# A change to a kernel

A Trainium2 kernel in raw Bass. Each change is traced through the code before it is run; then its result is given, and at the end why.

## The inputs

From the reference program:

~~~python
kernel_name = 'mk_adj_resnorm_d1_adj_r2_350559'
_drawn_inputs = setup_inputs
def setup_inputs(seed: int=0):
    np.random.seed(seed)
    _w = jnp.asarray
    def _rec_inputs():
        import jax
        import jax.numpy as jnp
        _gk = jax.random.key(seed)
        x = -0.006082 + 1.001 * jax.random.normal(jax.random.fold_in(_gk, 1), (32, 256, 64), jnp.float32)
        _a = jax.random.bernoulli(jax.random.fold_in(_gk, 2), 0.0078125, (32, 256, 256))
        _a = jnp.logical_or(_a, jnp.swapaxes(_a, -1, -2))
        _a = jnp.logical_or(_a, jnp.eye(256, dtype=bool))
        _af = _a.astype(jnp.float32)
        _af = _af * jax.random.uniform(jax.random.fold_in(_gk, 3), (32, 256, 256), jnp.float32, 0.05, 4.42607)
        adj = _af
        return (x, adj)
    x, adj = _rec_inputs()
    def _L0_gnn_setup():
        import jax, jax.numpy as jnp
        import numpy as np
        key = jax.random.key(seed)
        ks = jax.random.split(key, 6)
        B, N, F, H, O = (2, 256, 64, 192, 64)
        x = jax.random.normal(ks[0], (B, N, F), dtype=jnp.float32)
        adj = jax.random.normal(ks[1], (B, N, N), dtype=jnp.float32)
        W1 = jax.random.normal(ks[2], (2 * F, H), dtype=jnp.float32) * (1.0 / np.sqrt(2 * F))
        b1 = jax.random.normal(ks[3], (H,), dtype=jnp.float32) * 0.02
        W2 = jax.random.normal(ks[4], (H, O), dtype=jnp.float32) * (1.0 / np.sqrt(H))
        b2 = jax.random.normal(ks[5], (O,), dtype=jnp.float32) * 0.02
        return {'x': x, 'adj': adj, 'W1': W1, 'b1': b1, 'W2': W2, 'b2': b2}
    _L0_gnn_all = _L0_gnn_setup()
    _L0_gnn_in = {k: v for k, v in _L0_gnn_all.items() if k in ('W1', 'b1', 'W2', 'b2')}
    del _L0_gnn_all
    return {'x': x, 'adj': adj, 'L0_gnn_W1': _L0_gnn_in['W1'], 'L0_gnn_b1': _L0_gnn_in['b1'], 'L0_gnn_W2': _L0_gnn_in['W2'], 'L0_gnn_b2': _L0_gnn_in['b2']}
def setup_inputs(seed=0):
    import zlib
    import numpy as np
    out = dict(_drawn_inputs(seed))
    spreads = {}
    factors = {'L0_gnn_b1': 3.735}
    for name, (base, spread) in spreads.items():
        noise = np.random.default_rng([zlib.crc32(name.encode()), seed]).standard_normal(out[name].shape)
        drawn = base * np.exp(spread * noise) if base else spread * noise
        out[name] = jnp.asarray(drawn.astype(out[name].dtype))
    for name, factor in factors.items():
        out[name] = (out[name] * factor).astype(out[name].dtype)
    return out
~~~

## The kernel

This version passes the check below. Parts that the changes do not touch are left out, as marked.

~~~python
from contextlib import ExitStack
import numpy as np
import concourse.bass as bass
from concourse import mybir
ALU = mybir.AluOpType
ACT = mybir.ActivationFunctionType
F32 = mybir.dt.float32
BF16 = mybir.dt.bfloat16
F16 = mybir.dt.float16
I32 = mybir.dt.int32
AX = mybir.AxisListType
GRAPHS, N, F, H, O = 32, 256, 64, 192, 64
EPS = 1e-5
P = 128
NT = N // P
PAIRS = GRAPHS // 2
HT = H - P
TILES = 2 * NT
X_CHUNKS = 4
TOP = 13
LEAST_BOUND = 2.0 ** -80
EXPONENT = 0x7F800000
BIAS, MANTISSA = 127, 23
MARK = 2 * N
SMALL, NSMALL = 16, 8
CAPS = [256, 256, 256, 224, 184, 128, 88, 48, 48] + [SMALL] * NSMALL
START = [sum(CAPS[:s]) for s in range(len(CAPS))]
COLS = sum(CAPS)
BIG_SLOTS = len(CAPS) - NSMALL
def slots_given(rank):
    return sum(c > rank for c in CAPS)
UNITS = [
# ... lines 33 to 44 left out
NU = len(UNITS)
BANKS = 3
# ... lines 47 to 51 left out
SHIFTS = [len(u[3]) for u in UNITS]
SHIFTS_BEFORE = [sum(SHIFTS[:u]) for u in range(NU + 1)]
ADDS_BEFORE = [sum(adds_of(i) for i in range(u)) for u in range(NU + 1)]
NSHIFT, NADD = SHIFTS_BEFORE[NU], ADDS_BEFORE[NU]
NHOT = BIG_SLOTS + 1
GENERAL_STEPS = 7
CONSTS = {}
# ... lines 59 to 68 left out
        before=(p < np.arange(P)[None, :]) + MARK * np.eye(P),
# ... lines 70 to 74 left out
    at = 0
# ... lines 76 to 79 left out
class Pair:
    def __init__(self, i, offset, general=False):
# ... lines 82 to 84 left out
        self.side = offset % 2
        self.data = 2 * i + offset
        self.general = general
        self.i, self.offset = i, offset
    def follows(self, k):
        return not isinstance(self.n, int) or self.n >= k
    def at(self, distance):
        return Pair(self.i, self.offset + distance, self.general)
def build(nc, x, xT, adj, w1, b1, w2, b2, consts, out):
# ... lines 94 to 97 left out
    with ExitStack() as ctx:
        def sb(name, shape, dt=F32):
            return ctx.enter_context(nc.sbuf_tensor(name, shape, dt))
        def bank(name):
            return ctx.enter_context(nc.psum_tensor(name, [P, 512], F32))
        def sem(name):
            return ctx.enter_context(nc.semaphore(name))
        def both(name, shape, dt=F32):
            return [sb(f"{name}{s}", shape, dt) for s in range(2)]
        cst = sb("cst", [P, consts.shape[1]])
        def const(name):
            at, n = CONSTS[name]
            return cst[:, at:at + n]
# ... lines 111 to 114 left out
        before = sb("before", [P, P], BF16)
# ... lines 116 to 140 left out
        w2ms, w2ts = sb("w2ms", [P, O]), sb("w2ts", [P, 2, O])
        adj_sb = both("adj_sb", [P, TILES, N])
        x_sb = both("x_sb", [P, TILES, F])
        xT_sb = both("xT_sb", [F, 2 * N])
        mask = both("mask", [P, TILES, N], BF16)
        deg = both("deg", [P, TILES])
        deg16 = both("deg16", [P, TILES], BF16)
        neg_key = sb("neg_key", [P, TILES])
        rank = sb("rank", [P, TILES])
        junk = sb("junk", [P, TILES, N], BF16)
        junk2 = sb("junk2", [P, TILES, N], BF16)
        perm = both("perm", [P, TILES, N], BF16)
        permT = sb("permT", [P, TILES, N])
        maskT = sb("maskT", [P, TILES, N], BF16)
        slotT = sb("slotT", [P, TILES, N], F16)
        hot = both("hot", [P, TILES, COLS], BF16)
        excess_junk = sb("excess_junk", [1, 2 * N])
        over = sb("over", [1, 1])
        over_sum = sb("over_sum", [1, 1])
        over_int = sb("over_int", [1, 1], I32)
        xb = both("xb", [P, TILES, F])
        db = sb("db", [P, TILES, F])
        xh = sb("xh", [P, TILES, F], BF16)
# ... lines 164 to 166 left out
        xs = sb("xs", [F, 2 * N])
        vh = both("vh", [P, TILES, H], F16)
        vl = both("vl", [P, TILES, H], F16)
        um = both("um", [P, 2, N])
        ut = both("ut", [P, N])
        sm = both("sm", [P, 2, N])
        st = both("st", [P, N])
        NTMP = 3
        tmp = [sb(f"tmp{i}", [P, 512]) for i in range(NTMP)]
# ... lines 176 to 188 left out
        bx0, bx1, bx2, bx3 = (bank(f"bx{i}") for i in range(4))
        by = bank("by")
# ... lines 191 to 205 left out
        perm_ready = sem("perm_ready")
# ... lines 207 to 211 left out
        over_ready = sem("over_ready")
# ... lines 213 to 220 left out
        sums_started = sem("sums_started")
# ... lines 222 to 226 left out
        permT_ready, permT_copied = sem("permT_ready"), sem("permT_copied")
        y_ready, y_copied = sem("y_ready"), sem("y_copied")
        z_ready, z_added = sem("z_ready"), sem("z_added")
# ... lines 230 to 237 left out
        def general_loop(eng, body, after=None):
            eng.wait_ge(over_all, 1)
            needed = eng.value_load(over_int[0:1, 0:1], min_val=0, max_val=GRAPHS * N * N)
            with eng.If(needed > 0):
                with eng.Fori(0, PAIRS // 2) as i:
                    for side in range(2):
                        pair = Pair(i, side, general=True)
                        eng.wait_ge(normed, pair.n)
                        body(pair)
                if after:
                    after()
# ... lines 249 to 266 left out
            def body(pair, first=False):
                load_adj(pair)
                load_xT(pair.at(-1))
                load_x(pair)
                if not first:
                    store(pair.at(-4))
# ... lines 273 to 312 left out
        def _(eng):
# ... lines 314 to 338 left out
            def count_over(pair):
                eng.wait_ge(over_ready, pair.n + 1)
                eng.wait_ge(over_added, pair.n + 1)
                eng.tensor_tensor(over_sum[:, :], over_sum[:, :], over[:, :], ALU.add).then_inc(over_added, 1)
            def scale(pair):
                eng.wait_ge(mean_ready, pair.n + 1)
                if pair.follows(1):
                    eng.wait_ge(normed, pair.n)
                eng.tensor_tensor(centred[:, :, :], z[:, :, :],
                                  mean[:, :].unsqueeze(2).broadcast_to([P, TILES, O]), ALU.subtract
                                  ).then_inc(centred_ready, 1)
                eng.wait_ge(rstd_ready, pair.n + 1)
                eng.wait_ge(centred_ready, pair.n + 1)
                if pair.follows(2):
                    eng.wait_ge(stored[pair.side], 16 * pair.half)
                eng.tensor_tensor(o_sb[pair.side][:, :, :], centred[:, :, :],
                                  rstd[:, :].unsqueeze(2).broadcast_to([P, TILES, O]), ALU.mult).then_inc(normed, 1)
            def body(pair, order=True, prepare=True, finish=True):
                if prepare:
                    residual(pair.at(1))
                if finish:
                    scale(pair.at(-1))
                if prepare and not pair.general:
                    count_over(pair.at(1))
                if prepare:
                    low_v(pair.at(1), 0)
                    low_v(pair.at(1), 1)
                if order:
                    split_x(pair.at(2))
            eng.wait_ge(weights_loaded, 16 * 9)
            body(Pair(0, -2), prepare=False, finish=False)
            body(Pair(0, -1), finish=False)
            body(Pair(0, 0), finish=False)
            body(Pair(0, 1))
            with eng.Fori(1, PAIRS // 2 - 1) as i:
                body(Pair(i, 0))
                body(Pair(i, 1))
            body(Pair(0, PAIRS - 2), order=False)
            body(Pair(0, PAIRS - 1), order=False, prepare=False)
            body(Pair(0, PAIRS), order=False, prepare=False)
            eng.wait_ge(over_added, PAIRS + 1)
            eng.tensor_copy(over_int[:, :], over_sum[:, :]).then_inc(over_all, 1)
            def general(pair):
                body(pair.at(-2), prepare=False, finish=False)
                body(pair.at(-1), order=False, finish=False)
                body(pair.at(1), order=False, prepare=False)
            general_loop(eng, general)
        @block.scalar
        def _(eng):
            eng.wait_ge(consts_loaded, 16)
            for to, name in ((ident, "ident"), (signs, "signs"), (tie_row, "tie_row"), (neg_given, "neg_given"),
                             (before, "before"), (small_marks, "small_marks")):
                eng.copy(to[:, :], const(name)).then_inc(consts_ready, 1)
            def degrees(pair):
                eng.wait_ge(masks_ready, pair.n + 1)
                if pair.follows(2):
                    eng.wait_ge(xb_ready, pair.n - 1)
                for c in range(TILES):
                    eng.activation(junk[:, c, :], mask[pair.side][:, c, :], ACT.Copy,
                                   accum_out=deg[pair.side][:, c:c + 1]).then_inc(degrees_ready, 1)
            def ranks(pair):
                eng.wait_ge(keys_ready, pair.n + 1)
                if pair.follows(1):
                    eng.wait_ge(perm_ready, pair.n)
                for c in range(TILES):
                    g = c // NT
                    last = eng.activation(junk2[:, c, :], bx0[:, g * N:g * N + N], ACT.Sign,
                                          bias=neg_key[:, c:c + 1], accum_out=rank[:, c:c + 1])
                last.then_inc(ranks_ready, 1)
            def high_x(pair):
                eng.wait_ge(x_loaded[pair.side], 16 * (pair.half + 1))
                if pair.follows(1):
                    eng.wait_ge(xs_ready, pair.n)
                eng.copy(xh[:, :, :], x_sb[pair.side][:, :, :]).then_inc(xh_ready, 1)
            def middle_x(pair):
                eng.wait_ge(xr_ready, pair.n + 1)
                eng.copy(xm[:, :, :], xr[:, :, :]).then_inc(xm_ready, 1)
            def copy_maskT(pair):
                for g, b in enumerate((bx1, bx2)):
                    eng.wait_ge(maskT_ready, 2 * pair.n + g + 1)
                    if pair.follows(1):
                        eng.wait_ge(slots_ready, 2 * (pair.n - 1) + g + 1)
                    eng.copy(maskT[:, g * NT:g * NT + NT, :].rearrange("p t r -> p (t r)"),
                             b[:, :]).then_inc(maskT_copied, 1)
            def copy_slots(pair):
                if not pair.general and pair.follows(1):
                    eng.wait_ge(hot_ready, NHOT * pair.n)
                for g, b in enumerate((bx0, bx1)):
                    eng.wait_ge(slots_ready, 2 * pair.n + g + 1)
                    eng.copy(slotT[:, g * NT:g * NT + NT, :].rearrange("p t r -> p (t r)"),
                             b[:, :]).then_inc(slots_copied, 1)
            def look_over(pair):
                eng.wait_ge(excess_ready, pair.n + 1)
                eng.wait_ge(over_added, pair.n + 1)
                eng.activation(excess_junk[:, :], bx3[0:1, :], ACT.Relu, accum_out=over[:, :]).then_inc(over_ready, 1)
            def copy_xs(pair):
                eng.wait_ge(xs_ready, pair.n + 1)
                if pair.follows(1):
                    eng.wait_ge(u_ready, 2 * pair.n)
                eng.copy(xs[:, :], bx2[0:F, :]).then_inc(xs_copied, 1)
            def copy_u(pair):
                if not pair.general and pair.follows(2):
                    eng.wait_ge(shifted, NSHIFT * (pair.n - 1))
                eng.wait_ge(u_ready, 2 * pair.n + 1)
                eng.activation(um[pair.side][:, :, :].rearrange("p g r -> p (g r)"), bx0[:, :], ACT.Identity,
                               bias=b1ms[:, 0:1]).then_inc(u_copied, 1)
                eng.wait_ge(u_ready, 2 * pair.n + 2)
                eng.activation(ut[pair.side][:, :], bx1[:, 0:N], ACT.Identity,
                               bias=b1ts[:, 0:1]).then_inc(u_copied, 1)
            def high_v(pair, g):
                eng.wait_ge(v_ready, 2 * pair.n + g + 1)
                if not pair.general and pair.follows(2):
                    eng.wait_ge(gathered, NU * (pair.n - 1))
                b = (bx2, bx1)[g]
                eng.copy(vh[pair.side][:, g * NT:g * NT + NT, :].rearrange("p t h -> p (t h)"),
                         b[:, 0:NT * H]).then_inc(vh_ready, 1)
                if pair.follows(1):
                    eng.wait_ge(vl_ready, 2 * (pair.n - 1) + g + 1)
                eng.copy(vf[:, g * NT:g * NT + NT, :].rearrange("p t h -> p (t h)"),
                         b[:, 0:NT * H]).then_inc(vf_ready, 1)
            def copy_permT(pair):
                eng.wait_ge(permT_ready, pair.n + 1)
                if pair.follows(1):
                    eng.wait_ge(z_ready, pair.n)
                eng.copy(permT[:, :, :].rearrange("p t n -> p (t n)"), bx3[:, :].bitcast(BF16)).then_inc(permT_copied, 1)
            def copy_y(pair):
                eng.wait_ge(y_ready, pair.n + 1)
                if pair.follows(1):
                    eng.wait_ge(z_ready, pair.n)
                eng.copy(y_sb[:, :, :].rearrange("p t o -> p (t o)"), by[:, 0:TILES * O]).then_inc(y_copied, 1)
            def deviation(pair):
                eng.wait_ge(moments_ready, 4 * (pair.n + 1))
                if pair.follows(1):
                    eng.wait_ge(rstd_ready, pair.n)
                eng.activation(std[:, :], spread[:, :], ACT.Sqrt, scale=1.0 / O,
                               bias=const("eps")).then_inc(std_ready, 1)
            def body(pair, order=True, prepare=True, turn=True, finish=True):
                new, old, second = pair.at(1), pair.at(-1), pair.at(2)
                if prepare:
                    copy_maskT(new)
                    if not pair.general:
                        look_over(new)
                    copy_slots(new)
                if finish:
                    copy_y(old)
                if order:
                    degrees(second)
                if prepare:
                    copy_xs(new)
                    copy_u(new)
                if finish:
                    deviation(old)
                if prepare:
                    high_v(new, 0)
                    high_v(new, 1)
                if order:
                    high_x(second)
                    ranks(second)
                    middle_x(second)
                if turn:
                    copy_permT(pair)
            body(Pair(0, -2), prepare=False, turn=False, finish=False)
            body(Pair(0, -1), turn=False, finish=False)
            body(Pair(0, 0), finish=False)
            body(Pair(0, 1))
            with eng.Fori(1, PAIRS // 2 - 1) as i:
                body(Pair(i, 0))
                body(Pair(i, 1))
            body(Pair(0, PAIRS - 2), order=False)
            body(Pair(0, PAIRS - 1), order=False, prepare=False)
            body(Pair(0, PAIRS), order=False, prepare=False, turn=False)
            def general(pair):
                body(pair.at(-2), prepare=False, turn=False, finish=False)
                body(pair.at(-1), order=False, turn=False, finish=False)
                body(pair, order=False, prepare=False, finish=False)
                body(pair.at(1), order=False, prepare=False, turn=False)
            general_loop(eng, general)
        @block.tensor
        def _(eng):
            eng.wait_ge(consts_ready, 7)
            def spread_bounds():
                eng.wait_ge(scale_step, X_CHUNKS + 1)
                eng.matmul(ring[0][:, 0:H], ones32[0:F, :], w_abs[:, :], start=True, stop=True).then_inc(w_sums_ready, 1)
                eng.wait_ge(scale_step, X_CHUNKS + 2)
                eng.matmul(ring[1][0:1, 0:P], x_max1[:, :], const("ident"), start=True, stop=True).then_inc(x_turned, 1)
                eng.wait_ge(scale_step, X_CHUNKS + 4)
                eng.matmul(ring[2][:, 0:1], ones32[0:1, :], x_top[:, :], start=True, stop=True).then_inc(x_top_spread, 1)
            def keys(pair):
                eng.wait_ge(degrees_copied, 2 * (pair.n + 1))
                if pair.follows(1):
                    eng.wait_ge(u_copied, 2 * pair.n)
                for c in range(TILES):
                    eng.matmul(bx0[:, c * P:c * P + P], deg16[pair.side][:, c:c + 1].to_broadcast([P, P]),
                               ident[:, :], start=True, stop=False)
                    last = eng.matmul(bx0[:, c * P:c * P + P], ones[0:1, :], tie_row[0:1, c * P:c * P + P],
                                      start=False, stop=True)
                last.then_inc(keys_ready, 1)
            def turn_masks(pair):
                eng.wait_ge(perm_ready, pair.n + 1)
                if pair.follows(1):
                    eng.wait_ge(vf_ready, 2 * pair.n)
                for g, b in enumerate((bx1, bx2)):
                    for k in range(NT):
                        for t in range(NT):
                            last = eng.matmul(b[:, k * N:k * N + N], mask[pair.side][:, g * NT + t, k * P:k * P + P],
                                              perm[pair.side][:, g * NT + t, :], start=(t == 0), stop=(t == NT - 1))
                    last.then_inc(maskT_ready, 1)
            def excesses(pair):
                if pair.general:
                    eng.wait_ge(permT_copied, pair.n)
                elif pair.follows(2):
                    eng.wait_ge(permT_copied, pair.n - 1)
                for g in range(2):
                    for t in range(NT):
                        last = eng.matmul(bx3[:, g * N:g * N + N],
                                          deg16[pair.side][:, g * NT + t:g * NT + t + 1].to_broadcast([P, P]),
                                          perm[pair.side][:, g * NT + t, :], start=(t == 0),
                                          stop=(pair.general and t == NT - 1))
                    if not pair.general:
                        last = eng.matmul(bx3[:, g * N:g * N + N], ones[0:1, :], neg_given[0:1, g * N:g * N + N],
                                          start=False, stop=True)
                last.then_inc(excess_ready, 1)
            def number_slots(pair):
                for g, b in enumerate((bx0, bx1)):
                    eng.wait_ge(maskT_copied, 2 * pair.n + g + 1)
                    eng.matmul(b[:, 0:N], before[:, :], maskT[:, g * NT, :], start=True, stop=True)
                    eng.matmul(b[:, N:2 * N], ones[:, :], maskT[:, g * NT, :], start=True, stop=False)
                    eng.matmul(b[:, N:2 * N], before[:, :], maskT[:, g * NT + 1, :], start=False,
                               stop=True).then_inc(slots_ready, 1)
            def sort_x(pair):
                eng.wait_ge(xl_ready, pair.n + 1)
                eng.wait_ge(maskT_copied, 2 * pair.n + 2)
                steps = [(t, part) for t in range(NT) for part in (xh, xm, xl)]
                for g in range(2):
                    for s, (t, part) in enumerate(steps):
                        last = eng.matmul(bx2[0:F, g * N:g * N + N], part[:, g * NT + t, :],
                                          perm[pair.side][:, g * NT + t, :], start=(s == 0),
                                          stop=(s == len(steps) - 1))
                last.then_inc(xs_ready, 1)
            def hidden_u(pair):
                if not pair.follows(1):
                    eng.wait_ge(weights_ready, 9)
                eng.wait_ge(xs_copied, pair.n + 1)
                eng.wait_ge(slots_copied, 2 * pair.n + 2)
                eng.matmul(bx0[:, :], w1ab[:, 0:P], xs[:, :], start=True, stop=True).then_inc(u_ready, 1)
                for g in range(2):
                    last = eng.matmul(bx1[g * HT:g * HT + HT, 0:N], w1ab[:, P:H], xs[:, g * N:g * N + N],
                                      start=True, stop=True, skip_group_check=True)
                last.then_inc(u_ready, 1)
            def hidden_v(pair, g):
                eng.wait_ge(xT_loaded[pair.side], 16 * (pair.half + 1))
                if g == 1:
                    eng.wait_ge(u_copied, 2 * (pair.n + 1))
                b = (bx2, bx1)[g]
                for t in range(NT):
                    last = eng.matmul(b[:, t * H:t * H + H], xT_sb[pair.side][:, (g * NT + t) * P:(g * NT + t + 1) * P],
                                      w1n[0:F, :], start=True, stop=True)
                last.then_inc(v_ready, 1)
            def turn_perm(pair, next_started=True):
                eng.wait_ge(perm_ready, pair.n + 1)
                eng.wait_ge(sums_started, 3 * (pair.n + (2 if next_started else 1)))
                if not pair.general:
                    eng.wait_ge(over_ready, pair.n + (2 if next_started else 1))
                to = bx3[:, :].bitcast(BF16)
                for g in range(2):
                    for r in range(NT):
                        for t in range(NT):
                            at = (g * NT + r) * N + t * P
                            last = eng.transpose(to[:, at:at + P], perm[pair.side][:, g * NT + t, r * P:r * P + P],
                                                 ident[:, :])
                last.then_inc(permT_ready, 1)
            def project(pair):
                if pair.general:
                    eng.wait_ge(general_step, (pair.data + 1) * (N * GENERAL_STEPS))
                else:
                    eng.wait_ge(added, NADD * (pair.n + 1))
                if pair.follows(1):
                    eng.wait_ge(z_added, pair.n)
                for g in range(2):
                    for r in range(NT):
                        to = by[:, (g * NT + r) * O:(g * NT + r + 1) * O]
                        cols = slice(r * P, r * P + P)
                        eng.matmul(to, sm[pair.side][:, g, cols], w2ms[:, :], start=True, stop=False)
                        last = eng.matmul(to, st[pair.side][:, cols], w2ts[:, g, :], start=False, stop=True)
                last.then_inc(y_ready, 1)
            def unsort_y(pair):
                eng.wait_ge(y_copied, pair.n + 1)
                eng.wait_ge(permT_copied, pair.n + 1)
                for g in range(2):
                    for t in range(NT):
                        at = TILES * O + (g * NT + t) * O
                        for r in range(NT):
                            last = eng.matmul(by[:, at:at + O], permT[:, g * NT + r, t * P:t * P + P],
                                              y_sb[:, g * NT + r, :], start=(r == 0), stop=(r == NT - 1))
                last.then_inc(z_ready, 1)
            def gather_into(side, b, tile, selection, n):
                steps = [(k, part) for k in range(NT) for part in (vh, vl)]
                if tile == "main":
                    for g in range(2):
                        for s, (k, part) in enumerate(steps):
                            last = eng.matmul(b[:, g * n:g * n + n], part[side][:, g * NT + k, 0:P],
                                              selection(g * NT + k), start=(s == 0), stop=(s == len(steps) - 1))
                else:
                    for s, (k, part) in enumerate(steps):
                        for g in range(2):
                            last = eng.matmul(b[g * HT:g * HT + HT, 0:n], part[side][:, g * NT + k, P:H],
                                              selection(g * NT + k), start=(s == 0), stop=(s == len(steps) - 1),
                                              skip_group_check=True)
                return last
            def gather(pair, unit):
                tile, s0, s1, _ = UNITS[unit]
                c0, n = unit_cols(unit)
                if unit == 0:
                    eng.wait_ge(vl_ready, 2 * (pair.n + 1))
                eng.wait_ge(hot_ready, NHOT * pair.n + min(s1, NHOT))
                if unit >= BANKS:
                    eng.wait_ge(shifted, NSHIFT * pair.n + SHIFTS_BEFORE[unit - BANKS + 1])
                else:
                    before_it = max(u for u in range(NU) if u % BANKS == unit)
                    if pair.follows(1):
                        eng.wait_ge(shifted, NSHIFT * (pair.n - 1) + SHIFTS_BEFORE[before_it + 1])
                b = ring[unit % BANKS]
                gather_into(pair.side, b, tile, lambda c: hot[pair.side][:, c, c0:c0 + n], n).then_inc(gathered, 1)
            def prepare_all(pair):
                turn_masks(pair)
                excesses(pair)
                number_slots(pair)
                sort_x(pair)
                if not pair.follows(1):
                    spread_bounds()
                hidden_u(pair)
                hidden_v(pair, 0)
                hidden_v(pair, 1)
            def body(pair, order=True, prepare=True, finish=True):
                new, old, second = pair.at(1), pair.at(-1), pair.at(2)
                gather(pair, 0)
                if prepare:
                    turn_masks(new)
                gather(pair, 1)
                if prepare:
                    excesses(new)
                gather(pair, 2)
                if prepare:
                    number_slots(new)
                if finish:
                    project(old)
                gather(pair, 3)
                if prepare:
                    sort_x(new)
                gather(pair, 4)
                if finish:
                    unsort_y(old)
                gather(pair, 5)
                if prepare:
                    hidden_u(new)
                gather(pair, 6)
                if prepare:
                    hidden_v(new, 0)
                gather(pair, 7)
                if prepare:
                    hidden_v(new, 1)
                if order:
                    keys(second)
                gather(pair, 8)
                gather(pair, 9)
                turn_perm(pair, next_started=prepare)
                gather(pair, 10)
            keys(Pair(0, 0))
            prepare_all(Pair(0, 0))
            keys(Pair(0, 1))
            body(Pair(0, 0), finish=False)
            body(Pair(0, 1))
            with eng.Fori(1, PAIRS // 2 - 1) as i:
                body(Pair(i, 0))
                body(Pair(i, 1))
            body(Pair(0, PAIRS - 2), order=False)
            body(Pair(0, PAIRS - 1), order=False, prepare=False)
            project(Pair(0, PAIRS - 1))
            unsort_y(Pair(0, PAIRS - 1))
            def general(pair):
                keys(pair)
                prepare_all(pair)
                with eng.Fori(0, N) as s:
                    eng.wait_ge(vl_ready, 2 * (pair.n + 1))
                    eng.wait_ge(general_hot, pair.data * N + s + 1)
                    gather_into(pair.side, ring[0], "main", lambda c: hot[0][:, c, 0:N], N)
                    gather_into(pair.side, ring[1], "tail", lambda c: hot[0][:, c, 0:N], N
                                ).then_inc(general_gathered, 1)
                project(pair)
                turn_perm(pair, next_started=False)
                unsort_y(pair)
            general_loop(eng, general)
        @block.vector
        def _(eng):
            eng.memset(over_sum[:, :], 0.0).then_inc(over_added, 1)
            for half in range(2):
                other = slice((1 - half) * HT, (2 - half) * HT)
                eng.memset(w2t[other, half, :], 0.0).then_inc(weights_ready, 1)
            eng.memset(ones[:, :], 1.0).then_inc(consts_ready, 1)
            eng.memset(ones32[:, :], 1.0).then_inc(weights_ready, 1)
            eng.wait_ge(consts_ready, 7)
            def masks(pair):
                eng.wait_ge(adj_loaded[pair.side], 16 * (pair.half + 1))
                if pair.follows(2):
                    eng.wait_ge(excess_ready, pair.n - 1)
                eng.tensor_scalar(mask[pair.side][:, :, :], adj_sb[pair.side][:, :, :], 0.0, None,
                                  ALU.is_gt).then_inc(masks_ready, 1)
            def degree_keys(pair):
                eng.wait_ge(degrees_ready, TILES * (pair.n + 1))
                eng.tensor_copy(deg16[pair.side][:, :], deg[pair.side][:, :]).then_inc(degrees_copied, 1)
                if pair.follows(1):
                    eng.wait_ge(ranks_ready, pair.n)
                eng.scalar_tensor_tensor(out=neg_key[:, :], in0=deg[pair.side][:, :], scalar=-1.0,
                                         in1=const("neg_tie_col"), op0=ALU.mult,
                                         op1=ALU.add).then_inc(degrees_copied, 1)
            def permutation(pair):
                eng.wait_ge(ranks_ready, pair.n + 1)
                if pair.follows(2):
                    eng.wait_ge(permT_ready, pair.n - 1)
                for c in range(TILES):
                    last = eng.tensor_scalar(perm[pair.side][:, c, :], signs[:, :], rank[:, c:c + 1], None,
                                             ALU.is_equal)
                last.then_inc(perm_ready, 1)
            def scale_weights():
                eng.wait_ge(weights_loaded, 16 * 9)
                eng.scalar_tensor_tensor(out=w_abs[:, :], in0=w1b[:, :], scalar=-1.0, in1=w1b[:, :],
                                         op0=ALU.mult, op1=ALU.max).then_inc(scale_step, 1)
                for c in range(X_CHUNKS):
                    eng.wait_ge(x_all_loaded[c], 16)
                    eng.tensor_reduce(x_max[:, c:c + 1], x_all[:, c, :], AX.X, ALU.max,
                                      apply_absolute_value=True).then_inc(scale_step, 1)
                eng.wait_ge(scale_step, X_CHUNKS + 1)
                eng.tensor_reduce(x_max1[:, :], x_max[:, :], AX.X, ALU.max).then_inc(scale_step, 1)
# ... lines 772 to 799 left out
            def start_sums(pair):
                eng.wait_ge(u_copied, 2 * (pair.n + 1))
                eng.wait_ge(excess_ready, pair.n + 1)
                if not pair.general:
                    eng.wait_ge(over_ready, pair.n + 1)
                if pair.follows(2):
                    eng.wait_ge(y_ready, pair.n - 1)
                side = pair.side
                if pair.general:
                    eng.memset(sm[side][:, :, :], 0.0).then_inc(sums_started, 2)
                    eng.memset(st[side][:, :], 0.0).then_inc(sums_started, 1)
                    return
                eng.scalar_tensor_tensor(out=sm[side][:, :, :].rearrange("p g r -> p (g r)"),
                                         in0=um[side][:, :, :].rearrange("p g r -> p (g r)"), scalar=0.0,
                                         in1=bx3[:, :], op0=ALU.max, op1=ALU.mult).then_inc(sums_started, 1)
                for g in range(2):
                    rows = slice(g * HT, g * HT + HT)
                    eng.scalar_tensor_tensor(out=st[side][rows, :], in0=ut[side][rows, :], scalar=0.0,
                                             in1=bx3[rows, g * N:g * N + N], op0=ALU.max,
                                             op1=ALU.mult).then_inc(sums_started, 1)
            def selections(pair, first, last):
                if first == 0:
                    eng.wait_ge(slots_copied, 2 * (pair.n + 1))
                    if pair.follows(2):
                        eng.wait_ge(gathered, NU * (pair.n - 1))
                side = pair.side
                for s in range(first, last):
                    c0, n = START[s], CAPS[s]
                    if s < BIG_SLOTS:
                        eng.tensor_scalar(hot[side][:, :, c0:c0 + n], slotT[:, :, 0:n], float(MARK + s), None,
                                          ALU.is_equal).then_inc(hot_ready, 1)
                    else:
                        eng.tensor_tensor(
                            hot[side][:, :, c0:].rearrange("p c (s r) -> p c s r", r=SMALL),
                            slotT[:, :, 0:SMALL].unsqueeze(2).broadcast_to([P, TILES, NSMALL, SMALL]),
                            small_marks[:, :].rearrange("p (s r) -> p s r", r=SMALL).unsqueeze(1)
                            .broadcast_to([P, TILES, NSMALL, SMALL]),
                            ALU.is_equal).then_inc(hot_ready, 1)
# ... lines 838 to 847 left out
            def shift(pair, unit):
                tile = UNITS[unit][0]
                side = pair.side
                eng.wait_ge(gathered, NU * pair.n + unit + 1)
                b, to = ring[unit % BANKS], tmp[unit % NTMP]
                for first, slots in UNITS[unit][3]:
                    cap = CAPS[first]
                    if tile == "main":
                        u = um[side][:, :, 0:cap].unsqueeze(2).broadcast_to([P, 2, slots, cap])
                    else:
                        u = ut[side][:, 0:cap].unsqueeze(1).broadcast_to([P, slots, cap])
                    eng.tensor_tensor(views(pair, unit, (first, slots), to), views(pair, unit, (first, slots), b),
                                      u, ALU.add).then_inc(shifted, 1)
            def add(pair, unit):
                tile = UNITS[unit][0]
                side = pair.side
                sums = sm[side] if tile == "main" else st[side]
                t = tmp[unit % NTMP]
                eng.wait_ge(shifted, NSHIFT * pair.n + SHIFTS_BEFORE[unit + 1])
                if unit == 0:
                    eng.wait_ge(sums_started, 3 * (pair.n + 1))
                done = ADDS_BEFORE[unit]
                for first, slots in UNITS[unit][3]:
                    if first >= BIG_SLOTS:
                        continue
                    cap = CAPS[first]
                    v = views(pair, unit, (first, slots), t)
                    for s in range(slots):
                        to = sums[:, :, 0:cap] if tile == "main" else sums[:, 0:cap]
                        if done or pair.follows(1):
                            eng.wait_ge(added, NADD * pair.n + done)
                        eng.scalar_tensor_tensor(out=to, in0=v[:, :, s, :] if tile == "main" else v[:, s, :],
                                                 scalar=0.0, in1=to, op0=ALU.max, op1=ALU.add).then_inc(added, 1)
                        done += 1
# ... lines 882 to 887 left out
            def clamp_small(pair, unit):
                v, _, _, _, k = small_views(pair, unit)
                eng.wait_ge(shifted, NSHIFT * pair.n + SHIFTS_BEFORE[unit + 1])
                eng.tensor_scalar(v, v, 0.0, None, ALU.max).then_inc(clamped, 1)
            def reduce_small(pair, unit):
                _, turned, part, _, k = small_views(pair, unit)
                eng.wait_ge(clamped, 2 * pair.n + k + 1)
                eng.tensor_reduce(part, turned, AX.X, ALU.add).then_inc(reduced, 1)
            def add_small(pair, unit):
                _, _, part, to, k = small_views(pair, unit)
                eng.wait_ge(reduced, 2 * pair.n + k + 1)
                eng.wait_ge(added, NADD * pair.n + ADDS_BEFORE[unit + 1] - 1)
                eng.tensor_tensor(to, to, part, ALU.add).then_inc(added, 1)
            def normalise(pair):
                side = pair.side
                eng.wait_ge(z_ready, pair.n + 1)
                eng.wait_ge(xb_ready, pair.n + 1)
                if pair.follows(1):
                    eng.wait_ge(centred_ready, pair.n)
                zf = z[:, :, :].rearrange("p t o -> p (t o)")
                eng.tensor_tensor(zf, by[:, TILES * O:2 * TILES * O],
                                  xb[side][:, :, :].rearrange("p t f -> p (t f)"), ALU.add).then_inc(z_added, 1)
                eng.wait_ge(z_added, pair.n + 1)
                for c in range(TILES):
                    eng.bn_stats(stats[:, c, :], z[:, c, :]).then_inc(stats_ready, 1)
                eng.wait_ge(stats_ready, TILES * (pair.n + 1))
                eng.tensor_tensor(apart[:, :], stats[:, :, 1], stats[:, :, 4], ALU.subtract).then_inc(moments_ready, 1)
                eng.tensor_tensor(within[:, :], stats[:, :, 2], stats[:, :, 5], ALU.add).then_inc(moments_ready, 1)
                eng.wait_ge(moments_ready, 4 * pair.n + 1)
                eng.scalar_tensor_tensor(out=mean[:, :], in0=apart[:, :], scalar=-0.5, in1=stats[:, :, 1],
                                         op0=ALU.mult, op1=ALU.add).then_inc(mean_ready, 1)
                eng.scalar_tensor_tensor(out=across[:, :], in0=apart[:, :], scalar=O / 4.0, in1=apart[:, :],
                                         op0=ALU.mult, op1=ALU.mult).then_inc(moments_ready, 1)
                eng.wait_ge(moments_ready, 4 * pair.n + 3)
                eng.tensor_tensor(spread[:, :], within[:, :], across[:, :], ALU.add).then_inc(moments_ready, 1)
            def inverse_deviation(pair):
                eng.wait_ge(std_ready, pair.n + 1)
                if pair.follows(1):
                    eng.wait_ge(normed, pair.n)
                eng.reciprocal(rstd[:, :], std[:, :]).then_inc(rstd_ready, 1)
            def order_nodes(pair):
                masks(pair)
                degree_keys(pair)
            def prepare_all(pair):
                permutation(pair)
                if not pair.follows(1):
                    scale_weights()
                start_sums(pair)
                if not pair.general:
                    selections(pair, 0, NHOT)
            def body(pair, order=True, prepare=True, finish=True):
                new, old, second = pair.at(1), pair.at(-1), pair.at(2)
                if prepare:
                    permutation(new)
                shift(pair, 0)
                shift(pair, 1)
                add(pair, 0)
                if order:
                    masks(second)
                shift(pair, 2)
                add(pair, 1)
                shift(pair, 3)
                add(pair, 2)
                if prepare:
                    selections(new, 0, 1)
                shift(pair, 4)
                add(pair, 3)
                if prepare:
                    selections(new, 1, 3)
                shift(pair, 5)
                if order:
                    degree_keys(second)
                add(pair, 4)
                if finish:
                    normalise(old)
                shift(pair, 6)
                add(pair, 5)
                if prepare:
                    selections(new, 3, 5)
                if finish:
                    inverse_deviation(old)
                shift(pair, 7)
                add(pair, 6)
                if prepare:
                    start_sums(new)
                shift(pair, 8)
                add(pair, 7)
                if prepare:
                    selections(new, 5, 6)
                clamp_small(pair, 8)
                add(pair, 8)
                shift(pair, 9)
                reduce_small(pair, 8)
                if prepare:
                    selections(new, 6, 8)
                add_small(pair, 8)
                shift(pair, 10)
                add(pair, 9)
                clamp_small(pair, 10)
                add(pair, 10)
                if prepare:
                    selections(new, 8, 9)
                reduce_small(pair, 10)
                if prepare:
                    selections(new, 9, NHOT)
                add_small(pair, 10)
            order_nodes(Pair(0, 0))
            masks(Pair(0, 1))
            prepare_all(Pair(0, 0))
            degree_keys(Pair(0, 1))
            body(Pair(0, 0), finish=False)
            body(Pair(0, 1))
            with eng.Fori(1, PAIRS // 2 - 1) as i:
                body(Pair(i, 0))
                body(Pair(i, 1))
            body(Pair(0, PAIRS - 2), order=False)
            body(Pair(0, PAIRS - 1), order=False, prepare=False)
            normalise(Pair(0, PAIRS - 1))
            inverse_deviation(Pair(0, PAIRS - 1))
            def general(pair):
                side = pair.side
# ... lines 1009 to 1013 left out
                with eng.Fori(0, N) as s:
# ... lines 1015 to 1018 left out
                    eng.wait_ge(slots_copied, 2 * (pair.n + 1))
                    eng.wait_ge(sums_started, 3 * (pair.n + 1))
                    eng.tensor_scalar(hot[0][:, :, 0:N], slotT[:, :, :], mark, None,
                                      ALU.is_equal).then_inc(general_hot, 1)
# ... lines 1023 to 1043 left out
def kernel(**inputs):
# ... lines 1045 to 1058 left out
    args = [nc.dram_tensor(name, a.shape, mybir.dt.from_np(a.dtype), kind="ExternalInput").ap()
            for name, a in arrays.items()]
    out = nc.dram_tensor("out", (GRAPHS, N, F), F32, kind="ExternalOutput").ap()
# ... lines 1062 to 1064 left out
~~~

## The check

Each version is built for the chip and then run in the instruction-level simulator with its race detector on. The run must end, and the outputs must be finite and agree with the reference within bounds. A version can fail by a data race, a semaphore race, a deadlock, NaN or inf, wrong values, a read of memory that it has not written, or a refusal by the build. The simulator fills memory that was never written with NaN and refuses most reads of bytes that still belong to an earlier tile. The race detector takes semaphore waits and drains, with what follows from them, as order. Queue order serves between TensorE's matmuls and transposes, except in the row-tile case below; on another engine it does not order a compute instruction's write after an earlier compute instruction's read, whatever the distance. It also counts as data races, when nothing orders them, two engines on one PSUM bank and 32-partition quadrant, reads included; two matmuls from different row tiles of one tiling mode into one bank and quadrant; and two Pool instructions in which different Q7 cores both read or both write the same 16 partitions, the cores being counted from each operand's start partition. A wait on an engine's compute instruction covers its earlier compute instructions. Most reads of SBUF or PSUM bytes last written under another tensor's name are refused, padding included.

## Change 1, to the kernel above

~~~diff
--- before.py
+++ after.py
@@ -150,7 +150,7 @@
         junk = sb("junk", [P, TILES, N], BF16)
         junk2 = sb("junk2", [P, TILES, N], BF16)
         perm = both("perm", [P, TILES, N], BF16)
-        permT = sb("permT", [P, TILES, N])
+        permT = both("permT", [P, TILES, N])
         maskT = sb("maskT", [P, TILES, N], BF16)
         slotT = sb("slotT", [P, TILES, N], F16)
         hot = both("hot", [P, TILES, COLS], BF16)
@@ -458,9 +458,9 @@
                          b[:, 0:NT * H]).then_inc(vf_ready, 1)
             def copy_permT(pair):
                 eng.wait_ge(permT_ready, pair.n + 1)
-                if pair.follows(1):
-                    eng.wait_ge(z_ready, pair.n)
-                eng.copy(permT[:, :, :].rearrange("p t n -> p (t n)"), bx3[:, :].bitcast(BF16)).then_inc(permT_copied, 1)
+                if pair.follows(2):
+                    eng.wait_ge(z_ready, pair.n - 1)
+                eng.copy(permT[pair.side][:, :, :].rearrange("p t n -> p (t n)"), bx3[:, :].bitcast(BF16)).then_inc(permT_copied, 1)
             def copy_y(pair):
                 eng.wait_ge(y_ready, pair.n + 1)
                 if pair.follows(1):
@@ -474,29 +474,31 @@
                                bias=const("eps")).then_inc(std_ready, 1)
             def body(pair, order=True, prepare=True, turn=True, finish=True):
                 new, old, second = pair.at(1), pair.at(-1), pair.at(2)
+                if turn:
+                    copy_permT(pair)
                 if prepare:
                     copy_maskT(new)
                     if not pair.general:
                         look_over(new)
                     copy_slots(new)
-                if finish:
-                    copy_y(old)
                 if order:
                     degrees(second)
                 if prepare:
                     copy_xs(new)
                     copy_u(new)
                 if finish:
-                    deviation(old)
+                    copy_y(old)
                 if prepare:
                     high_v(new, 0)
-                    high_v(new, 1)
                 if order:
                     high_x(second)
                     ranks(second)
+                if prepare:
+                    high_v(new, 1)
+                if order:
                     middle_x(second)
-                if turn:
-                    copy_permT(pair)
+                if finish:
+                    deviation(old)
             body(Pair(0, -2), prepare=False, turn=False, finish=False)
             body(Pair(0, -1), turn=False, finish=False)
             body(Pair(0, 0), finish=False)
@@ -544,10 +546,8 @@
                                               perm[pair.side][:, g * NT + t, :], start=(t == 0), stop=(t == NT - 1))
                     last.then_inc(maskT_ready, 1)
             def excesses(pair):
-                if pair.general:
+                if pair.follows(1):
                     eng.wait_ge(permT_copied, pair.n)
-                elif pair.follows(2):
-                    eng.wait_ge(permT_copied, pair.n - 1)
                 for g in range(2):
                     for t in range(NT):
                         last = eng.matmul(bx3[:, g * N:g * N + N],
@@ -594,11 +594,10 @@
                     last = eng.matmul(b[:, t * H:t * H + H], xT_sb[pair.side][:, (g * NT + t) * P:(g * NT + t + 1) * P],
                                       w1n[0:F, :], start=True, stop=True)
                 last.then_inc(v_ready, 1)
-            def turn_perm(pair, next_started=True):
-                eng.wait_ge(perm_ready, pair.n + 1)
-                eng.wait_ge(sums_started, 3 * (pair.n + (2 if next_started else 1)))
+            def turn_perm(pair):
+                eng.wait_ge(sums_started, 3 * (pair.n + 1))
                 if not pair.general:
-                    eng.wait_ge(over_ready, pair.n + (2 if next_started else 1))
+                    eng.wait_ge(over_ready, pair.n + 1)
                 to = bx3[:, :].bitcast(BF16)
                 for g in range(2):
                     for r in range(NT):
@@ -628,7 +627,7 @@
                     for t in range(NT):
                         at = TILES * O + (g * NT + t) * O
                         for r in range(NT):
-                            last = eng.matmul(by[:, at:at + O], permT[:, g * NT + r, t * P:t * P + P],
+                            last = eng.matmul(by[:, at:at + O], permT[pair.side][:, g * NT + r, t * P:t * P + P],
                                               y_sb[:, g * NT + r, :], start=(r == 0), stop=(r == NT - 1))
                 last.then_inc(z_ready, 1)
             def gather_into(side, b, tile, selection, n):
@@ -672,6 +671,7 @@
             def body(pair, order=True, prepare=True, finish=True):
                 new, old, second = pair.at(1), pair.at(-1), pair.at(2)
                 gather(pair, 0)
+                turn_perm(pair)
                 if prepare:
                     turn_masks(new)
                 gather(pair, 1)
@@ -680,28 +680,27 @@
                 gather(pair, 2)
                 if prepare:
                     number_slots(new)
+                gather(pair, 3)
+                if prepare:
+                    sort_x(new)
+                gather(pair, 4)
+                if prepare:
+                    hidden_u(new)
                 if finish:
                     project(old)
-                gather(pair, 3)
-                if prepare:
-                    sort_x(new)
-                gather(pair, 4)
+                gather(pair, 5)
+                if prepare:
+                    hidden_v(new, 0)
+                gather(pair, 6)
+                if order:
+                    keys(second)
+                if prepare:
+                    hidden_v(new, 1)
+                gather(pair, 7)
                 if finish:
                     unsort_y(old)
-                gather(pair, 5)
-                if prepare:
-                    hidden_u(new)
-                gather(pair, 6)
-                if prepare:
-                    hidden_v(new, 0)
-                gather(pair, 7)
-                if prepare:
-                    hidden_v(new, 1)
-                if order:
-                    keys(second)
                 gather(pair, 8)
                 gather(pair, 9)
-                turn_perm(pair, next_started=prepare)
                 gather(pair, 10)
             keys(Pair(0, 0))
             prepare_all(Pair(0, 0))
@@ -725,7 +724,7 @@
                     gather_into(pair.side, ring[1], "tail", lambda c: hot[0][:, c, 0:N], N
                                 ).then_inc(general_gathered, 1)
                 project(pair)
-                turn_perm(pair, next_started=False)
+                turn_perm(pair)
                 unsort_y(pair)
             general_loop(eng, general)
         @block.vector
@@ -937,8 +936,6 @@
                     selections(pair, 0, NHOT)
             def body(pair, order=True, prepare=True, finish=True):
                 new, old, second = pair.at(1), pair.at(-1), pair.at(2)
-                if prepare:
-                    permutation(new)
                 shift(pair, 0)
                 shift(pair, 1)
                 add(pair, 0)
@@ -952,34 +949,34 @@
                     selections(new, 0, 1)
                 shift(pair, 4)
                 add(pair, 3)
+                if order:
+                    degree_keys(second)
                 if prepare:
                     selections(new, 1, 3)
                 shift(pair, 5)
-                if order:
-                    degree_keys(second)
                 add(pair, 4)
+                if prepare:
+                    start_sums(new)
+                shift(pair, 6)
+                add(pair, 5)
+                if prepare:
+                    selections(new, 3, 6)
+                shift(pair, 7)
+                add(pair, 6)
                 if finish:
                     normalise(old)
-                shift(pair, 6)
-                add(pair, 5)
-                if prepare:
-                    selections(new, 3, 5)
+                shift(pair, 8)
+                add(pair, 7)
+                if prepare:
+                    selections(new, 6, 8)
                 if finish:
                     inverse_deviation(old)
-                shift(pair, 7)
-                add(pair, 6)
-                if prepare:
-                    start_sums(new)
-                shift(pair, 8)
-                add(pair, 7)
-                if prepare:
-                    selections(new, 5, 6)
                 clamp_small(pair, 8)
                 add(pair, 8)
                 shift(pair, 9)
+                if order:
+                    permutation(second)
                 reduce_small(pair, 8)
-                if prepare:
-                    selections(new, 6, 8)
                 add_small(pair, 8)
                 shift(pair, 10)
                 add(pair, 9)
@@ -995,6 +992,7 @@
             masks(Pair(0, 1))
             prepare_all(Pair(0, 0))
             degree_keys(Pair(0, 1))
+            permutation(Pair(0, 1))
             body(Pair(0, 0), finish=False)
             body(Pair(0, 1))
             with eng.Fori(1, PAIRS // 2 - 1) as i:
~~~

### Trace

1. The hunks in the diff's order.
 - `permT` becomes a pair of `[P, TILES, N]` F32 tiles, 4 KiB more per partition.
 - `copy_permT` indexes `permT[pair.side]` and waits `z_ready` one pair later (`follows(2)`, `pair.n - 1`).
 - ACT `body`: `copy_permT(pair)` goes first; `copy_y(old)` goes after `copy_u`; `high_v(new, 1)` goes after `ranks(second)`; `deviation(old)` goes last, after `middle_x(second)`.
 - `excesses` waits `permT_copied >= pair.n` whenever `follows(1)` (bank bx3).
 - `turn_perm` loses the `perm_ready` wait and `next_started`.
 - `unsort_y` reads `permT[pair.side]`.
 - PE `body`: `turn_perm(pair)` follows `gather(pair, 0)`; `project`, `unsort_y`, `hidden_u`, `hidden_v` and `keys` sit at other gathers.
 - PE general: the call `turn_perm(pair)`.
 - DVE `body`: `permutation(second)` near the end replaces `permutation(new)` at the start; `degree_keys`, `start_sums`, `normalise`, `inverse_deviation` and the selections move.
 - DVE start: `permutation(Pair(0, 1))` is added.

2. `permT`. Does a double buffer with the weaker wait lose a reader? `copy_permT(2)` writes `permT[0]` after `z_ready >= 1`, which `unsort_y(0)` raises after its reads of `permT[0]`. `unsort_y(pair)` waits `permT_copied >= pair.n + 1`, so side and writer agree. The space total cannot be formed, because tensor lines are left out; the growth is small.

3. bx3. For pair 0, `prepare_all` runs `excesses(0)`; `look_over(0)` and `start_sums(0)` read it, the latter after `over_ready >= 1`. `turn_perm(0)` in `body(Pair(0, 0))` waits `sums_started >= 3` and `over_ready >= 1`, so both readers are finished. `copy_permT(0)` reads after `permT_ready >= 1`. `excesses(1)` waits `permT_copied >= 1`. A middle trip n has the same chain: excesses(n), look_over, start_sums, turn_perm(n), copy_permT(n), excesses(n+1). Accesses to the bank stay serial.

4. The removed `perm_ready` wait. `turn_masks(pair)` waited `perm_ready >= pair.n + 1` earlier on the same PE queue, in `prepare_all(Pair(0, 0))` or the body before, so the matrix is there.

5. `permutation(second)`. Is `perm[pair.side]` overwritten while PE reads it? Its wait is `permT_ready >= second.n - 1`, which is pair.n + 1. That is raised by `turn_perm(pair)`, the last PE reader of this perm after `turn_masks`, `excesses` and `sort_x` of the pair. It closes. `ranks(second)` overwrites `rank` only after `perm_ready >= second.n`, so `permutation(new)` has read it.

6. bx0, bx1, bx2 and by in the new PE order. `keys(second)` waits `u_copied >= 2 * second.n`, so `copy_u(new)` has left bx0. `hidden_v(new, 0)` writes bx2 after `hidden_u` waited `xs_copied`. `hidden_v(new, 1)` writes bx1 after `u_copied >= 2 * (new.n + 1)`. `turn_masks` of the next pair waits `vf_ready >= 2 * pair.n`. In `by`, `unsort_y` waits `y_copied` and `project` waits `z_added`. No new conflict.

7. `start_sums(new)` waits `y_ready >= new.n - 1`. `project(old)` stands before gather 5 on PE, while `start_sums` follows `shift(pair, 5)` and `add(pair, 4)` on DVE, so the producer needs nothing after it. `u_copied` for `new` comes from ACT after `degrees(second)`, whose `masks(second)` is early on DVE. No cycle here.

8. Start-up. DVE `permutation(Pair(0, 1))` waits `ranks_ready >= 2`. ACT `body(Pair(0, -1))` runs `ranks(1)` after `high_v(0, 0)`. PE runs `keys(1)` after `prepare_all(0)`, and DVE has already run `degree_keys(1)`. Then ACT runs `high_v(0, 1)` and `middle_x(1)`. GpSimd in `body(Pair(0, -1))` runs `residual(0)`, `count_over(0)`, `low_v(0, 0)`, `low_v(0, 1)`, `split_x(1)`; `high_v(0, 1)` precedes `middle_x(1)` on ACT, so `low_v` can be fed. The trips with `finish=False` contain no `deviation` and no `scale`.

9. The ACT tail with `finish` and `order` both true: does `deviation(old)` behind `middle_x(second)` still get reached? The GpSimd body is untouched. It calls `residual(pair.at(1))`, `scale(pair.at(-1))`, `count_over`, `low_v` twice, and only then `split_x(pair.at(2))`. The first trip with both flags is `body(Pair(0, 1))`: old is 0, second is 3.
 - ACT: `middle_x(3)` waits `eng.wait_ge(xr_ready, pair.n + 1)`, that is 4, and `deviation(0)` is queued after it.
 - GpSimd: `scale(0)` waits `eng.wait_ge(rstd_ready, pair.n + 1)`, that is 1, before `split_x(3)`.
 - DVE: `rstd_ready` is raised by `inverse_deviation(0)`, which waits `std_ready >= 1`.
 - ACT: `std_ready` is raised only by `deviation(0)`.

10. The body of `split_x` is left out, so who raises `xr_ready`? No printed ACT, PE or DVE line does. In `body(Pair(0, -2))` GpSimd runs only `split_x(0)` while ACT runs `high_x(0)` and `middle_x(0)`: xh, then xr, then xm. PE's `sort_x` needs xl after that. The call list thus gives xr to `split_x`. Had `residual` raised it, `residual(3)` would stand in the GpSimd body for pair 2, behind the same `scale(0)`, so the cycle would hold too. The count agrees: one increment per pair, three present from pairs 0 to 2, and 4 wanted.

11. Could `scale(0)` pass by another route? It needs `rstd_ready >= 1`, and only `inverse_deviation` increments it. Before the change, `deviation(old)` stood ahead of `high_x(second)` and `middle_x(second)` on ACT, so GpSimd could finish `scale(old)` and reach `split_x(second)`. Each engine runs its own instruction stream and meets the others only through semaphores, as the Trainium skill's architecture page says, so nothing lets ACT skip to `deviation(0)`.

12. Weighing: banks, permT and perm are ordered by steps 2 to 7. The moved `deviation(old)` closes a cycle: ACT `middle_x(3)` → GpSimd `split_x(3)` behind `scale(0)` → DVE `inverse_deviation(0)` → ACT `deviation(0)` behind `middle_x(3)`. It is met on every schedule, in `body(Pair(0, 1))`, before any output could be wrong. The forecast is a hang; the one reservation is the unseen body of `split_x`.

Verdict before the run: it deadlocks (chance of passing: 4 in 100).

### Result

The version deadlocked.

~~~text
DeadlockException: Deadlock detected!
simulate(): machine quiescent with 10 timeline(s) still parked — deadlock:
  Core 0: PL waits for DVE, DVE waits for ACT, ACT waits for PL.
  The program has branches, so an instruction said to be still to come may never run.
  Core 0: PL is stuck at I-283 (EventSemaphore, just before kernel.py:354): rstd_ready (Sem163) is 0 and must be >= 1. DVE I-3028 (Reciprocal, kernel.py:926) would add 1, but DVE is stuck at it; 7 more instructions would add to it.
  Core 0: DVE is stuck at I-3028 (Reciprocal, kernel.py:926): std_ready (Sem162) is 0 and must be >= 1. ACT I-696 (Activation, kernel.py:473) would add 1, but comes 2 instructions after I-694, where ACT is stuck; 7 more instructions would add to it.
  Core 0: ACT is stuck at I-694 (TensorCopy, kernel.py:415): xr_ready (Sem136) is 3 and must be >= 4. PL I-296 (TensorTensor, kernel.py:318) would add 1, but comes 9 instructions after I-283, where PL is stuck; 4 more instructions would add to it.
  Core 0: SP is stuck at I-4122 (FusedRegOps, just before kernel.py:266): normed (Sem166) is 0 and must be >= 1. PL I-284 (TensorTensor, kernel.py:354) would add 1, but comes 1 in
~~~

## Trying a fix

Steps 9 and 10 found it. PL's `rstd_ready` (0, needs 1) is `scale(0)`, DVE's `std_ready` (0, needs 1) `inverse_deviation(0)`, ACT's `xr_ready` (3, needs 4) `middle_x(3)`, with `deviation(0)` two instructions later. The repair must put `deviation(old)` before `middle_x(second)`. The SP line is cut.

~~~diff
--- before.py
+++ after.py
@@ -496,8 +496,8 @@
                 if prepare:
                     high_v(new, 1)
+                if finish:
+                    deviation(old)
                 if order:
                     middle_x(second)
-                if finish:
-                    deviation(old)
             body(Pair(0, -2), prepare=False, turn=False, finish=False)
             body(Pair(0, -1), turn=False, finish=False)
~~~

`deviation(old)` now needs `normalise(old)`, hence `unsort_y(old)` after gather 7. Everything PE wants of ACT before that, `copy_u(new)`, `degrees(second)` and `copy_y(old)` among it, stands earlier on ACT. Then `inverse_deviation(old)`, `scale(old)`, `low_v` and `split_x(second)` can run in turn, and `middle_x(second)` is fed. No count or tensor changes. The risk is a race that the hang hid in the new orders, or a wait in the left-out GpSimd helpers; the printed bank and buffer waits all close. Chance of passing: 90 in 100.

The patched version passed the check.

The run confirms that the cycle is gone; the patched version was not run on a chip. The patch cures the fault and gives up only `middle_x(second)` ahead of `deviation(old)`. "The repair must put `deviation(old)` before `middle_x(second)`" is too strong: if `split_x`, whose body is left out, raises `xr_ready`, moving `scale` behind it in the GpSimd `body` would also remove an edge of the cycle.

## Why change 1 failed

The rule that decides the case is that an engine's stream stops at its unmet wait, so an increment queued behind that wait cannot serve what the wait depends on. It comes from the code and the message, with the Trainium skill's architecture page for the separate instruction streams. A chip, not run, would hang at the same unsatisfiable waits.

The trace in hindsight. The real cause was reached. Step 9 decided it, by running the first trip with both flags; step 10 supplied the likely source of `xr_ready`.

Recounted: 4 × 256 × 4 bytes gives the 4 KiB of step 1.

Step 10 rested on the left-out body of `split_x`, inferred from call order. The result settles that the missing increment is a Pool instruction behind `scale(0)`'s wait; that it lies in `split_x` is likely, and the repair fits it.

The patched version keeps the permT, perm and bank orders of steps 2 to 7 and passes, so the check found no second fault there.

To carry over. When a change moves a producer later on one engine's queue, or a wait ahead of it, list what each other engine waits for from it and what those engines must still issue first. Run each kind of trip, among them the first in which all the optional parts are active, to see whether the waits form a cycle.
